# A change to a kernel

A Trainium2 kernel in raw Bass. Each change is traced through the code before it is run; then its result is given, and at the end why.

## The inputs

From the reference program:

~~~python
kernel_name = 'mk_gps_d1_gnn_r8_198a88'
~~~

The reference program's inputs, by name, type and shape:

~~~text
x: float32 [6250, 256]
src: int32 [206250]
dst: int32 [206250]
edge_attr_16: float32 [206250, 16]
L0_gnn_W1: float32 [256, 256]
L0_gnn_b1: float32 [256]
L0_gnn_W2: float32 [256, 256]
L0_gnn_b2: float32 [256]
L0_gnn_eps: float32 [1]
L0_mix_Wq: float32 [256, 256]
L0_mix_Wkv: float32 [512, 256]
L0_mix_Wproj: float32 [256, 256]
L0_mix_bproj: float32 [256]
L0_ffn_W_ih: float32 [1024, 256]
L0_ffn_W_hh: float32 [1024, 256]
L0_ffn_b_ih: float32 [1024]
L0_ffn_b_hh: float32 [1024]
L0_ffn_W_lin: float32 [2, 256]
L0_ffn_b_lin: float32 [2]
L0_ffn_fw_att: float32 [1, 256]
L0_ffn_bw_att: float32 [1, 256]
~~~

## The kernel

This version passes the check below. Parts that the changes do not touch are left out, as marked.

~~~python
from contextlib import ExitStack
import concourse.bass as bass
from concourse import mybir
F32 = mybir.dt.float32
BF16 = mybir.dt.bfloat16
I32 = mybir.dt.int32
ALU = mybir.AluOpType
ACT = mybir.ActivationFunctionType
AX = mybir.AxisListType.X
ds = bass.ds
P = 128
N, D = 6250, 256
E = 206250
TP = 125
NT = N // TP
BN = 250
NB = N // BN
EPS = 1e-5
XCH = 5
XT = NT // XCH
EB = 2048
EJ = EB // P
NS = -(-E // EB)
ETAIL = E - (NS - 1) * EB
WIN = 128
WSHIFT = 7
G4 = 4 * D
LS = 50
CH = N // LS
HC = 2 * CH
TOL2 = float(2.0 ** -16) ** 2
COUNT_FROM_ONE = ("m_mm", "pj_ps", "step_done", "pool_tick", "xt_A", "xt_agg", "pj_act", "h_v", "so_act", "k_v", "q_v",
                  "mix_st", "pass_mm", "pre_st0", "pre_st1", "pre_used0", "pre_used1")
BIG = 12800
def build(nc, a, out):
    x, src, dst = a["x"], a["src"], a["dst"]
    xn_d = nc.dram_tensor("xn_rows", (N + 1, D), F32).ap()
    mix_d = nc.dram_tensor("x_plus_mix", (NB, P, 2 * BN), F32).ap()
    pre_d = nc.dram_tensor("gates_of_x", (LS, P, 4 * HC), F32).ap()
    win_d = nc.dram_tensor("windows", (NS, 2), I32).ap()
    with ExitStack() as ctx:
        def sb(name, cols, dt=F32, parts=P):
            return ctx.enter_context(nc.sbuf_tensor(name, [parts, cols], dt))
        def sem(name):
            return ctx.enter_context(nc.semaphore(name))
# ... lines 46 to 56 left out
        hs = bufB[:, 0:(LS + 1) * HC].rearrange("p (t c j) -> p t c j", c=2, j=CH)
        pre_out = [bufB[:, 256 + v * 4 * HC:256 + (v + 1) * 4 * HC].rearrange("p (g n) -> p g n", g=4) for v in range(2)]
        pre_in = [bufA[:, v * 4 * HC:(v + 1) * 4 * HC].rearrange("p (g n) -> p g n", g=4) for v in range(2)]
# ... lines 60 to 68 left out
        wihv, whhv = (w[:, :].rearrange("p (k o) -> p k o", k=2) for w in (wih, whh))
# ... lines 70 to 77 left out
        ident = sb("ident", P)
        iota_f, pass_off = sb("iota_f", WIN), sb("pass_off", N // WIN + 2)
        ones = sb("ones", P)
# ... lines 81 to 99 left out
        tick = sb("tick", 32)
        ctxb = sb("ctxb", 2 * P)[:, :].rearrange("p (a n) -> p a n", a=2)
        ksb = sb("ksb", 2 * P)[:, :].rearrange("p (a n) -> p a n", a=2)
        worst, good, flag = sb("worst", 1), sb("good", 1), sb("flag", 1, I32)
# ... lines 104 to 120 left out
        tg_c = [scr[:, 512 * v:512 * v + 2 * HC].rearrange("p (a n) -> p a n", a=2) for v in (0, 1)]
        s_if = scr[:, 1024:1024 + 2 * HC].rearrange("p (a n) -> p a n", a=2)
        s_o, th = scr[:, 1536:1536 + HC], scr[:, 1536 + HC:1536 + 2 * HC]
        prod = scr[:, 2048:2048 + 2 * HC].rearrange("p (a n) -> p a n", a=2)
        init_c = scr[:, 2560:2560 + HC].rearrange("p (c j) -> p c j", c=2)
        h_low = scr[:, 2816:2816 + HC].bitcast(BF16).rearrange("p (u c j) -> p u c j", u=2, c=2)
        pre_kept = [[w[:, 0:2 * HC].rearrange("p (g n) -> p g n", g=2) for w in pair] for pair in ((wq, wk), (wv, wp))]
        dif = src_buf[:, G4:G4 + 4 * (CH - 1)].bitcast(F32).rearrange("p (a j) -> p a j", a=4)
        lg0, gsel = [scr[:, v * BN:(v + 1) * BN] for v in range(2)], scr[:, 512:512 + BN]
        suf, res = part[2:4], part[4:6]
        outs = [w[0:TP, :].rearrange("p (t d) -> p t d", d=D) for w in (wq, wk)]
        psum = ctx.enter_context(nc.psum_tensor("psum", [P, 8, 512], F32))
        def bank(b, c=2, w=BN, parts=P):
            return psum[0:parts, b, 0:c * w].rearrange("p (c n) -> p c n", c=c)
        S = {n: sem(n) for n in (
            "ld_edges", "ld_w", "ld_w12", "ld_small", "ld_bias", "src_filled", "ident_ok", "const_ok", "const_v",
            "edge_v", "rel_ok", "win_st", "win_ok", "tr_ps", "tr_sb", "ln_v", "ln_std", "ln_r", "std_act", "eps_v", "xn_ok", "xn_st", "filled",
            "bias_v", "bias_mv", "agg_zero",
            "idx_ok", "pool_tick", "gat0", "gat1", "oh_ok", "pass_mm", "agg_v", "step_done",
            "xr_ld0", "xr_ld1", "xt_ps", "xt_agg", "xt_slot", "xt_A", "k_ps", "k_neg", "k_act", "q_neg", "k_v", "m_mm",
            "ctx_sb", "ctx_z", "ctx_ps", "ctx_v",
            "q_ps", "q_act", "q_v", "nd_ps", "nd_v", "pj_ps", "pj_act", "mix_st", "x2_ld0", "x2_ld1",
            "y1_ps", "y1_act", "mx_ld0", "mx_ld1", "y2_ps", "x1_v", "mean_ps", "xc_v", "sq_act", "var_ps", "var_v", "xs_v",
            "st_v", "g_mm", "i_mm", "f_mm", "o_mm", "si_act", "sf_act", "so_act", "prod_v", "c_v", "th_act", "h_v",
            "sw_d", "sw_v", "cnt_mm", "flag_v", "w_low", "pre_mm", "kept_v", "pre_st0", "pre_st1", "pre_ld0", "pre_ld1", "pre_used0", "pre_used1",
            "pe_swept", "lin_v", "lg_mm", "lg_act", "lg_g", "lg_v", "cum_v", "suf_act", "t_v", "out_mm", "out_act", "out_st0", "out_st1")}
        ld_x = [sem(f"ld_x{q}") for q in range(XCH)]
        groups = []
        for g in range(EJ // 4):
            groups.append(([dst_f[:, (4 * g + j) * P:(4 * g + j + 1) * P] for j in range(4)], NS,
                           relT[:, 4 * g:4 * g + 4, :], "edge"))
# ... lines 152 to 162 left out
        def gnn_schedule(e, step):
            with e.Fori(0, NT // 2) as i:
                for u in range(2):
                    step(2 * i + u, u, "tile", 2 * i + u)
            step(None, None, "context", None)
            with e.Fori(0, (NB - 1) // 2) as i:
                for v in range(2):
                    step(NT + 4 * i + 2 * v, 0, "block", 2 * i + v, v)
                    step(NT + 4 * i + 2 * v + 1, 1, None, None)
            step(NT + 2 * NB - 2, 0, "block", NB - 1, 0)
            for s in range(NT + 2 * NB - 1, NS):
                step(s, s % 2, None, None)
        GATE_ORDER = (2, 0, 1, 3)
        def skewed(e, iteration, stages):
            first = stages + 1
            for i in range(first):
                iteration(i, i % 2)
            pairs = (NB - first) // 2
            with e.Fori(0, pairs) as r:
                for u in range(2):
                    iteration(first + 2 * r + u, (first + u) % 2, inner=True)
            for i in range(first + 2 * pairs, NB + stages - 1):
                iteration(i, i % 2)
# ... lines 186 to 214 left out
            def step(s, u, what, b, v=0):
                if what == "tile":
                    sp.wait_ge(S["m_mm"], 1 + b)
                    sp.dma_start(xr_s[u], xn_d[ds(b * TP, TP), :]).then_inc(S[f"xr_ld{u}"], 16)
                if what == "block":
                    sp.wait_ge(S["pj_ps"], 1 + b)
                    sp.dma_start(x2[v],
                                 x[ds(b * BN, BN), :].rearrange("(t p) d -> p t d", p=TP)).then_inc(S[f"x2_ld{v}"], 16)
                    sp.wait_ge(S["pj_act"], 1 + b + 1)
                    sp.dma_start(mix_d[ds(b, 1), :, :].rearrange("b p n -> p (b n)"),
                                 mixo[:, :]).then_inc(S["mix_st"], 16)
# ... lines 226 to 230 left out
            def tail(i, par, inner=False):
                if inner or i < NB:
                    if inner or i >= 2:
                        sp.wait_ge(S["x1_v"], 2 * (i - 1))
                    sp.dma_start(mixi[par], mix_d[ds(i, 1), :, :].rearrange("b p (c n) -> p (b c) n", c=2)).then_inc(S[f"mx_ld{par}"], 16)
# ... lines 236 to 246 left out
            def store(i, par):
                sp.wait_ge(S["out_act"], i + 1)
                sp.dma_start(out[ds(i * BN, BN), :].rearrange("(t p) d -> p t d", p=TP), outs[par]).then_inc(S[f"out_st{par}"], 16)
# ... lines 250 to 286 left out
            def step(s, u, what, b, v=0):
                if what == "context":
                    return
                first = isinstance(s, int) and s < 2
                if not first:
                    pool.wait_ge(S["step_done"], 1 + s)
                pool.wait_ge(S["pool_tick"], 1 + s)
                pool.tensor_copy(idx[:, u, :], srcT[:, :, ds(s, 1)].rearrange("p j s -> p (j s)")).then_inc(S["idx_ok"], 1)
                pool.wait_ge(S["idx_ok"], s + 1)
                pool.tensor_tensor(tick[0:1, 0:1], ones[0:1, 0:1], ones[0:1, 0:1], ALU.add
                                   ).then_inc(S["pool_tick"], 1)
                for j in range(EJ):
                    pool.indirect_dma_start(out=gath[:, u, j, :], out_offset=None, in_=xn_d,
                                            in_offset=bass.IndirectOffsetOnAxis(ap=idx[:, u, j:j + 1], axis=0)
                                            ).then_inc(S[f"gat{u}"], 16)
# ... lines 302 to 304 left out
                pool.tensor_copy(whb[c], whhv[:, c, :]).then_inc(S["w_low"], 1)
        @block.tensor
        def _(pe):
# ... lines 308 to 432 left out
            def gate_bank(u, m):
                return psum[:, 4 * u + m // 2, (m % 2) * CH:(m % 2 + 1) * CH]
            def project(t, u):
                for g in GATE_ORDER:
                    mm(psum[:, 4 * u + g, 0:HC], bias24[:, :], sel24[:, g * HC:(g + 1) * HC],
                       start=True, stop=False, skip_group_check=True)
                    for m in (2 * g, 2 * g + 1):
                        for c in range(2):
                            last = mm(gate_bank(u, m), wihv[:, c, m * P:(m + 1) * P],
                                      ls_in[:, ds(t, 1), c, :].rearrange("p t j -> p (t j)"),
                                      start=False, stop=False, skip_group_check=True)
                    last.then_inc(S["pre_mm"], 1)
            def put_back(gates, u):
                for g in GATE_ORDER:
                    last = mm(psum[:, 4 * u + g, 0:HC], ident[:, :], gates[g], start=True, stop=False, skip_group_check=True)
                return last
            def recur(weights, h, u, gates, done):
                for m in gates:
                    for c in range(2):
                        last = mm(gate_bank(u, m), weights[c][:, m * P:(m + 1) * P], h[c],
                                  start=False, stop=(c == 1), skip_group_check=True)
                last.then_inc(done, 1)
            def first_step(t, u):
                h = [h_low[:, u, c, :] for c in range(2)]
                pe.wait_ge(S["h_v"], 1 + t)
                pe.wait_ge(S["kept_v"], 4 * t + 1)
                recur(whb, h, u, (4, 5), S["g_mm"])
                pe.wait_ge(S["kept_v"], 4 * t + 2)
                recur(whb, h, u, (0, 1), S["i_mm"])
                pe.wait_ge(S["kept_v"], 4 * t + 3)
                recur(whb, h, u, (2, 3), S["f_mm"])
                pe.wait_ge(S["kept_v"], 4 * t + 4)
                recur(whb, h, u, (6, 7), S["o_mm"])
                pe.wait_ge(S["so_act"], 1 + t)
            kept = [[pre_kept[v][g // 2][:, g % 2, :] for g in range(4)] for v in range(2)]
            back = [[pre_in[v][:, g, :] for g in range(4)] for v in range(2)]
            pe.wait_ge(S["w_low"], 2)
            project(0, 0)
            with pe.Fori(0, LS // 2 - 1) as i:
                for u in range(2):
                    first_step(2 * i + u, u)
                    project(2 * i + u + 1, 1 - u)
            first_step(LS - 2, 0)
            project(LS - 1, 1)
            first_step(LS - 1, 1)
            put_back(kept[0], 0)
            pe.wait_ge(S["st_v"], 7)
            def time_step(done, t, u):
                h = [hs[:, ds(t, 1), c, :].rearrange("p t j -> p (t j)") for c in range(2)]
                weights = [whhv[:, c, :] for c in range(2)]
                pe.wait_ge(S["h_v"], 1 + done)
                recur(weights, h, u, (4, 5), S["g_mm"])
                recur(weights, h, u, (0, 1), S["i_mm"])
                recur(weights, h, u, (2, 3), S["f_mm"])
                recur(weights, h, u, (6, 7), S["o_mm"])
                pe.wait_ge(S["so_act"], 1 + done)
            k_r_, go = pe.alloc_register("pe_sweeps"), pe.alloc_register("pe_go")
            pe.reg_mov(k_r_, 0)
            pe.reg_mov(go, CH)
            with pe.While(lambda: pe.snap(go) > pe.snap(k_r_)):
                kv = pe.snap(k_r_)
                base = pe.snap(kv * LS + LS)
                before = pe.snap(kv * (LS // 2 - 1))
                time_step(base, 0, 0)
                put_back(kept[1], 1)
                with pe.Fori(0, LS // 2 - 1) as i:
                    time_step(pe.snap(base + 2 * i + 1), 2 * i + 1, 1)
                    pe.wait_ge(S["pre_ld0"], 16 * (before + i) + 16)
                    put_back(back[0], 0).then_inc(S["pre_used0"], 1)
                    time_step(pe.snap(base + 2 * i + 2), 2 * i + 2, 0)
                    pe.wait_ge(S["pre_ld1"], 16 * (before + i) + 16)
                    put_back(back[1], 1).then_inc(S["pre_used1"], 1)
                time_step(pe.snap(base + LS - 1), LS - 1, 1)
                put_back(kept[0], 0)
                pe.wait_ge(S["sw_v"], kv + 1)
                mm(psum[0:1, 4, 0:1], good[:, :], ones[:, 0:1], start=True, stop=True).then_inc(S["cnt_mm"], 1)
                pe.wait_ge(S["flag_v"], kv + 1)
                pe.reg_add(k_r_, kv, 1)
                pe.reg_mov(go, pe.value_load(flag[0:1, 0:1], min_val=0, max_val=CH))
            mm(psum[0:1, 5, 0:1], ones[:, 0:1], ones[:, 0:1], start=True, stop=True).then_inc(S["pe_swept"], 1)
            pe.wait_ge(S["lin_v"], 1)
            def logits(i, par, first):
                if not first:
                    pe.wait_ge(S["lg_g"], i - 1)
                for l in range(2):
                    for k in range(2):
                        last = mm(psum[:, 6 + par, l * BN:(l + 1) * BN], lin_rep[:, 2 * l + k, :],
                                  hs[:, ds(2 * i + 1, 2), k, :], start=(k == 0), stop=(k == 1))
                last.then_inc(S["lg_mm"], 1)
# ... lines 522 to 527 left out
            def rows(i, par, first):
                pe.wait_ge(S["t_v"], 4 * i + 4)
                if not first:
                    pe.wait_ge(S["out_act"], i - 1)
                for t in range(2):
                    for c in range(2):
                        last = pe.transpose(psum[0:TP, par, t * D + c * P:t * D + (c + 1) * P],
                                            res[par][:, c, t * TP:(t + 1) * TP], ident[:, :])
                last.then_inc(S["out_mm"], 1)
# ... lines 537 to 543 left out
        def _(act):
            fn = act.activation
            act.wait_ge(S["eps_v"], 1)
            for n, (blocks, rows, to, kind) in enumerate(groups):
# ... lines 548 to 552 left out
                act.wait_ge(S["tr_ps"], n + 1)
                fn(to, psum[:, 4 + n % 4, :].rearrange("p (j n) -> p j n", j=4)[:, :, 0:rows], ACT.Copy).then_inc(S["tr_sb"], 1)
            act.wait_ge(S["ld_small"], 128)
            def elu_parts(e, r, z, negated, done, b):
                fn(e, z, ACT.Relu, scale=-1.0).then_inc(S[negated], 1)
                fn(r, z, ACT.Relu)
                act.wait_ge(S[negated], b + 1)
                fn(e, e, ACT.Exp, scale=-1.0).then_inc(S[done], 1)
            def step(s, u, what, b, v=0):
                if what == "tile":
                    act.wait_ge(S["xt_ps"], b + 1)
                    act.wait_ge(S["xt_agg"], 1 + b)
                    fn(xt_s[u], bank(2 + u, 2, TP), ACT.Copy).then_inc(S["xt_slot"], 1)
                    act.wait_ge(S["xt_slot"], b + 1)
                    fn(xnT[:, :, ds(b * TP, TP)], xt_s[u], ACT.Copy).then_inc(S["xt_A"], 1)
                    act.wait_ge(S["k_ps"], b + 1)
                    act.wait_ge(S["k_v"], 1 + b)
                    elu_parts(k_e, k_r, psum[0:TP, 4 + u, 0:D], "k_neg", "k_act", b)
                if what == "block":
                    act.wait_ge(S["q_ps"], b + 1)
                    act.wait_ge(S["q_v"], 1 + b)
                    elu_parts(part[0], part[1], bank(2), "q_neg", "q_act", b)
                    act.wait_ge(S["pj_ps"], 1 + b + 1)
                    act.wait_ge(S["mix_st"], 1 + b * 16)
                    for m in range(2):
                        last = fn(mixo[:, m * BN:(m + 1) * BN], bank(5)[:, m, :], ACT.Identity, bias=bpc[:, m:m + 1])
                    last.then_inc(S["pj_act"], 1)
            gnn_schedule(act, step)
            def tail(i, par, inner=False):
                ok = lambda s: inner or 0 <= i - s < NB
                if ok(0):
# ... lines 584 to 586 left out
                    for m in range(2):
                        fn(y1[par][:, m, :], bank(par)[:, m, :], ACT.Relu, bias=b1c[:, m:m + 1]).then_inc(S["y1_act"], 1)
                if ok(2):
                    b, q = i - 2, par
                    act.wait_ge(S["xc_v"], b + 1)
                    if inner or b >= 2:
                        act.wait_ge(S["var_ps"], b - 1)
                    fn(sq[q], xc[q], ACT.Square).then_inc(S["sq_act"], 1)
                if ok(3):
                    b, q = i - 3, 1 - par
                    act.wait_ge(S["var_ps"], b + 1)
                    if inner or b >= 2:
                        act.wait_ge(S["var_v"], b - 1)
                    fn(sd[q], psum[:, 6 + q, 0:BN], ACT.Sqrt, bias=eps_ln[:, :]).then_inc(S["std_act"], 1)
            skewed(act, tail, 4)
            act.wait_ge(S["st_v"], 4)
            def time_step(now, u):
                act.wait_ge(S["g_mm"], now)
                fn(tg_c[u][:, 0, :], psum[:, 4 * u + 2, 0:HC], ACT.Tanh)
                act.wait_ge(S["i_mm"], now)
                fn(s_if[:, 0, :], psum[:, 4 * u, 0:HC], ACT.Sigmoid).then_inc(S["si_act"], 1)
                act.wait_ge(S["f_mm"], now)
                fn(s_if[:, 1, :], psum[:, 4 * u + 1, 0:HC], ACT.Sigmoid).then_inc(S["sf_act"], 1)
                act.wait_ge(S["o_mm"], now)
                fn(s_o[:, :], psum[:, 4 * u + 3, 0:HC], ACT.Sigmoid).then_inc(S["so_act"], 1)
                act.wait_ge(S["c_v"], now)
                fn(th[:, :], tg_c[1 - u][:, 1, :], ACT.Tanh).then_inc(S["th_act"], 1)
            with act.Fori(0, LS // 2) as i:
                for u in range(2):
                    time_step(act.snap(2 * i + u + 1), u)
            for v in range(2):
                act.wait_ge(S[f"pre_st{v}"], 1 + 16 * (LS // 2 - 1))
            act.wait_ge(S["kept_v"], 4 * LS)
            k_r_, go = act.alloc_register("act_sweeps"), act.alloc_register("act_go")
            act.reg_mov(k_r_, 0)
            act.reg_mov(go, CH)
            with act.While(lambda: act.snap(go) > act.snap(k_r_)):
                kv = act.snap(k_r_)
                base = act.snap(kv * LS + LS)
                before = act.snap(kv * (LS // 2 - 1))
                with act.Fori(0, LS // 2 - 1) as i:
                    for u in range(2):
                        time_step(act.snap(base + 2 * i + u + 1), u)
                        act.wait_ge(S[f"pre_used{u}"], 1 + before + i)
                        act.dma_start(pre_in[u].rearrange("p g n -> p (g n)"),
                                      pre_d[ds(2 * i + u + 2, 1), :, :].rearrange("t p n -> (t p) n")).then_inc(S[f"pre_ld{u}"], 16)
                for u in range(2):
                    time_step(act.snap(base + LS - 1 + u), u)
                act.wait_ge(S["flag_v"], kv + 1)
                act.reg_add(k_r_, kv, 1)
                act.reg_mov(go, act.value_load(flag[0:1, 0:1], min_val=0, max_val=CH))
            def logits(i, par, first):
                act.wait_ge(S["lg_mm"], i + 1)
                if not first:
                    act.wait_ge(S["lg_g"], i - 1)
                fn(lg0[par], psum[:, 6 + par, 0:BN], ACT.Identity, bias=blc[:, 0:1]).then_inc(S["lg_act"], 1)
            logits(0, 0, True)
            logits(1, 1, True)
# ... lines 645 to 649 left out
            def suffix(i, par):
                if not isinstance(i, int) or i >= 2:
                    act.wait_ge(S["t_v"], 4 * i - 4)
                for c in range(2):
                    last = fn(suf[par][:, c, :], cum[:, c, ds(i * BN + 1, BN)], ACT.Identity, bias=tbw[:, c:c + 1],
                              scale=nbw[:, c:c + 1])
                last.then_inc(S["suf_act"], 1)
            def rows_out(i, par):
                act.wait_ge(S["out_mm"], i + 1)
                if not isinstance(i, int) or i >= 2:
                    act.wait_ge(S[f"out_st{par}"], 8 * (i - par))
                fn(outs[par], psum[0:TP, par, :].rearrange("p (t d) -> p t d", t=2), ACT.Copy).then_inc(S["out_act"], 1)
            suffix(0, 0)
            for i in (1, 2):
# ... lines 664 to 669 left out
            rows_out(NB - 1, (NB - 1) % 2)
        @block.vector
        def _(dve):
            tt, ts, stt = dve.tensor_tensor, dve.tensor_scalar, dve.scalar_tensor_tensor
            dve.memset(eps_ln[:, :], EPS).then_inc(S["eps_v"], 1)
            for c, n in enumerate(COUNT_FROM_ONE, 8):
                dve.memset(tick[0:1, c:c + 1], 0.0).then_inc(S[n], 1)
            dve.memset(src_i[96:NS, :], N).then_inc(S["src_filled"], 1)
            dve.memset(ident[:, :], 0.0).then_inc(S["filled"], 1)
            dve.memset(sel24[0:8, :], 0.0).then_inc(S["filled"], 1)
            dve.memset(ones[:, :], 1.0)
            dve.memset(zrow, 0.0).then_inc(S["filled"], 1)
            dve.wait_ge(S["ld_edges"], 80)
# ... lines 683 to 687 left out
            dve.tensor_copy(win_i[0:NS, 0:1], mn[0:NS, :]).then_inc(S["edge_v"], 1)
            tt(win_i[0:NS, 2:3], mx[0:NS, :], mn[0:NS, :], ALU.subtract).then_inc(S["edge_v"], 1)
            dve.wait_ge(S["edge_v"], 4)
            ts(win_i[0:NS, 3:4], win_i[0:NS, 2:3], WSHIFT, None, ALU.arith_shift_right).then_inc(S["edge_v"], 1)
            ts(dst_f, dst_f, mn[0:NS, 0:1], None, ALU.subtract).then_inc(S["rel_ok"], 1)
            dve.wait_ge(S["edge_v"], 5)
            ts(win_i[0:NS, 1:2], win_i[0:NS, 3:4], 1.0, None, ALU.add).then_inc(S["edge_v"], 1)
            dve.tensor_copy(src_f, src_i).then_inc(S["rel_ok"], 1)
            def row_stats(q):
                dve.wait_ge(ld_x[q], 16)
                for t in range(XT):
                    last = dve.bn_stats(stats[0:TP, 6 * t:6 * t + 6], x_rows[:, q * XT + t, :])
                last.then_inc(S["ln_v"], 1)
                dve.wait_ge(S["ln_v"], 2 * q + 1)
                for t in range(XT):
                    last = dve.bn_aggr(mv[q % 2][0:TP, 2 * t:2 * t + 2], stats[0:TP, 6 * t:6 * t + 6])
                last.then_inc(S["ln_v"], 1)
                dve.wait_ge(S["ln_v"], 2 * q + 2)
            def row_norm(q):
                dve.wait_ge(S["ln_std"], q + 1)
                dve.reciprocal(rstd[q % 2][0:TP, :], rstd[q % 2][0:TP, :]).then_inc(S["ln_r"], 1)
                dve.wait_ge(S["ln_r"], q + 1)
                for t in range(XT):
                    last = ts(x_rows[:, q * XT + t, :], x_rows[:, q * XT + t, :], mv[q % 2][0:TP, 2 * t:2 * t + 1],
                              rstd[q % 2][0:TP, t:t + 1], ALU.subtract, ALU.mult)
                last.then_inc(S["xn_ok"], 1)
                dve.wait_ge(S["xn_ok"], q + 1)
# ... lines 715 to 746 left out
            def step(s, u, what, b, v=0):
                if what == "context":
                    dve.wait_ge(S["m_mm"], 1 + NT)
                    dve.tensor_copy(MT[:, :], psum[:, 6, :]).then_inc(S["ctx_sb"], 1)
                    dve.tensor_copy(ksum[:, :], psum[:, 7, 0:D]).then_inc(S["ctx_sb"], 1)
                    dve.memset(ctxb[:, :, :], 0.0).then_inc(S["ctx_z"], 1)
                    dve.memset(ksb[:, :, :], 0.0).then_inc(S["ctx_z"], 1)
                    dve.wait_ge(S["ctx_z"], 2)
                    dve.wait_ge(S["ctx_ps"], 1)
                    for h in range(2):
                        for g in range(4):
                            q = slice(32 * g, 32 * g + 32)
                            dve.tensor_copy(ctxb[q, h, q], psum[q, 2, h * P + 32 * g:h * P + 32 * g + 32])
                            last = dve.tensor_copy(ksb[q, h, q], psum[q, 3, h * P + 32 * g:h * P + 32 * g + 32])
                    last.then_inc(S["ctx_v"], 1)
                    return
                base = dve.value_load(win_row[0:1, ds(s * 2, 1)], min_val=0, max_val=N - 1)
                n = dve.value_load(win_row[0:1, ds(s * 2 + 1, 1)], min_val=1, max_val=NT)
                p0 = dve.snap(passes)
                with dve.Fori(0, n) as k:
                    dve.wait_ge(S["pass_mm"], 1 + p0 + k)
                    stt(onehot, relT[:, :, ds(s, 1)].broadcast_to([P, EJ, WIN]), pass_off[:, ds(k, 1)],
                        iota_f[:, :].unsqueeze(1).broadcast_to([P, EJ, WIN]), ALU.subtract, ALU.is_equal).then_inc(S["oh_ok"], 1)
                    dve.wait_ge(S["pass_mm"], 1 + p0 + k + 1)
                    at = nc.s_assert_within(base + k * WIN, 0, N - 1,
                                            skip_runtime_bounds_check_because="it is at most the largest of dst")
                    w = agg[:, :, ds(at, WIN)]
                    tt(w, psum[:, 0, 0:2 * WIN].rearrange("p (c w) -> p c w", c=2), w, ALU.add).then_inc(S["agg_v"], 1)
                    dve.wait_ge(S["agg_v"], p0 + k + 1)
                dve.reg_add(passes, p0, n)
                dve.wait_ge(S["step_done"], 1 + s + 1)
                dve.memset(tick[0:1, 2:3], 0.0).then_inc(S["step_done"], 1)
                if what == "tile":
                    dve.wait_ge(S["xt_slot"], b + 1)
                    w = agg[:, :, ds(b * TP, TP)]
                    stt(w, xt_s[u], eps1, w, ALU.mult, ALU.add).then_inc(S["xt_agg"], 1)
                    dve.wait_ge(S["k_act"], b + 1)
                    tt(k_s[u], k_e, k_r, ALU.add).then_inc(S["k_v"], 1)
                    dve.wait_ge(S["xt_agg"], 1 + b + 2)
                if what == "block":
                    dve.wait_ge(S["q_act"], b + 1)
                    dve.wait_ge(S["mix_st"], 1 + b * 16)
                    tt(part[2], part[0], part[1], ALU.add).then_inc(S["q_v"], 1)
                    dve.wait_ge(S["nd_ps"], b + 1)
                    ts(rec, bank(4), 1e-6, None, ALU.max).then_inc(S["nd_v"], 1)
                    dve.wait_ge(S["nd_v"], 3 * b + 1)
                    dve.reciprocal(rec, rec).then_inc(S["nd_v"], 1)
                    dve.wait_ge(S["nd_v"], 3 * b + 2)
                    tt(part[3], bank(3), rec, ALU.mult).then_inc(S["nd_v"], 1)
# ... lines 796 to 828 left out
            dve.wait_ge(S["y1_ps"], NB)
            dve.memset(hs[:, 0, :, :], 0.0).then_inc(S["st_v"], 1)
            dve.wait_ge(S["xs_v"], NB)
            dve.wait_ge(S["var_ps"], NB)
            dve.wait_ge(S["var_ps"], NB)
            dve.memset(init_c[:, :, :], 0.0).then_inc(S["st_v"], 1)
            dve.memset(tg_c[0][:, 1, :], 0.0).then_inc(S["st_v"], 1)
            dve.memset(h_low[:, 0, :, :], 0.0).then_inc(S["st_v"], 1)
            dve.wait_ge(S["st_v"], 4)
            def time_step(now, u, h, gate_o, tanh_c):
                dve.wait_ge(S["si_act"], now)
                tt(prod[:, 0, :], s_if[:, 0, :], tg_c[u][:, 0, :], ALU.mult)
                dve.wait_ge(S["sf_act"], now)
                tt(prod[:, 1, :], s_if[:, 1, :], tg_c[u][:, 1, :], ALU.mult).then_inc(S["prod_v"], 1)
                dve.wait_ge(S["prod_v"], now)
                tt(tg_c[1 - u][:, 1, :], prod[:, 0, :], prod[:, 1, :], ALU.add).then_inc(S["c_v"], 1)
                dve.wait_ge(S["th_act"], now)
                tt(h, gate_o, tanh_c, ALU.mult).then_inc(S["h_v"], 1)
            def keep(t, u, to):
                for j, g in enumerate(GATE_ORDER):
                    dve.wait_ge(S["pre_mm"], 4 * t + j + 1)
                    dve.tensor_copy(to[g], psum[:, 4 * u + g, 0:HC]).then_inc(S["kept_v"], 1)
            def first_step(t, u):
                time_step(t + 1, u, h_low[:, 1 - u, :, :].rearrange("p c j -> p (c j)"), s_o[:, :], th[:, :])
# ... lines 853 to 862 left out
            with dve.Fori(2, LS // 2) as i:
                for v in range(2):
                    dve.wait_ge(S[f"pre_st{v}"], 1 + 16 * (i - 1))
                    keep(2 * i + v, v, to_store[v])
                    first_step(2 * i + v, v)
            dve.wait_ge(S["h_v"], 1 + LS)
            cN = tg_c[0][:, 1, :].rearrange("p (c j) -> p c j", c=2)
            dve.tensor_copy(init_c[:, :, 1:CH], cN[:, :, 0:CH - 1]).then_inc(S["st_v"], 1)
            dve.tensor_copy(hs[:, 0, :, 1:CH], h_low[:, 0, :, 0:CH - 1]).then_inc(S["st_v"], 1)
            dve.wait_ge(S["st_v"], 6)
            dve.tensor_copy(cN, init_c[:, :, :]).then_inc(S["st_v"], 1)
            dve.wait_ge(S["st_v"], 7)
            for v in range(2):
                dve.wait_ge(S[f"pre_st{v}"], 1 + 16 * (LS // 2 - 1))
            k_r_, go = dve.alloc_register("dve_sweeps"), dve.alloc_register("dve_go")
            dve.reg_mov(k_r_, 0)
            dve.reg_mov(go, CH)
            with dve.While(lambda: dve.snap(go) > dve.snap(k_r_)):
                kv = dve.snap(k_r_)
                base = dve.snap(kv * LS + LS)
                with dve.Fori(0, LS // 2) as i:
                    for u in range(2):
                        now = dve.snap(base + 2 * i + u + 1)
                        time_step(now, u, hs[:, ds(2 * i + u + 1, 1), :, :].rearrange("p t c j -> p (t c j)"), s_o[:, :], th[:, :])
                dve.wait_ge(S["h_v"], 1 + base + LS)
                cN = tg_c[0][:, 1, :].rearrange("p (c j) -> p c j", c=2)
                tt(dif[:, 0:2, :], hs[:, LS, :, 0:CH - 1], hs[:, 0, :, 1:CH], ALU.subtract)
                tt(dif[:, 2:4, :], cN[:, :, 0:CH - 1], init_c[:, :, 1:CH], ALU.subtract).then_inc(S["sw_d"], 1)
                dve.wait_ge(S["sw_d"], kv * 6 + 1)
                tt(dif[:, :, :], dif[:, :, :], dif[:, :, :], ALU.mult).then_inc(S["sw_d"], 1)
                dve.tensor_copy(init_c[:, :, 1:CH], cN[:, :, 0:CH - 1]).then_inc(S["sw_d"], 1)
                dve.tensor_copy(hs[:, 0, :, 1:CH], hs[:, LS, :, 0:CH - 1]).then_inc(S["sw_d"], 1)
                dve.wait_ge(S["sw_d"], kv * 6 + 4)
                dve.tensor_reduce(worst[:, :], dif[:, :, :].rearrange("p a j -> p (a j)"), AX, ALU.max).then_inc(S["sw_d"], 1)
                dve.tensor_copy(cN, init_c[:, :, :]).then_inc(S["sw_d"], 1)
                dve.wait_ge(S["sw_d"], kv * 6 + 6)
                ts(good[:, :], worst[:, :], TOL2, None, ALU.is_le).then_inc(S["sw_v"], 1)
                dve.wait_ge(S["cnt_mm"], kv + 1)
                ts(flag[0:1, :], psum[0:1, 4, 0:1], P - 0.5, float(CH), ALU.is_lt, ALU.mult).then_inc(S["flag_v"], 1)
                dve.wait_ge(S["flag_v"], kv + 1)
                dve.reg_add(k_r_, kv, 1)
                dve.reg_mov(go, dve.value_load(flag[0:1, 0:1], min_val=0, max_val=CH))
            dve.wait_ge(S["pe_swept"], 1)
            dve.tensor_copy(lin_rep, lin_c[:, :].unsqueeze(2).broadcast_to([P, 4, P])).then_inc(S["lin_v"], 1)
            dve.memset(cum[:, :, 0:1], 0.0).then_inc(S["cum_v"], 1)
            def gate(i, par, first):
                dve.wait_ge(S["lg_act"], i + 1)
                stt(gsel[:, :], psum[:, 6 + par, BN:2 * BN], blc[:, 1:2], lg0[par], ALU.add, ALU.is_gt).then_inc(S["lg_g"], 1)
                dve.wait_ge(S["lg_g"], i + 1)
                for c in range(2):
                    last = tt(cum[:, c, 1:N + 1].rearrange("p (j t) -> p t j", t=LS)[:, ds(2 * i, 2), :],
                              hs[:, ds(2 * i + 1, 2), c, :], gsel[:, :].rearrange("p (t j) -> p t j", t=2), ALU.mult)
                last.then_inc(S["lg_v"], 1)
                dve.wait_ge(S["lg_v"], i + 1)
# ... lines 917 to 920 left out
            for c in range(2):
                dve.tensor_tensor_scan(cum[:, c, 1:N + 1], ones[:, 0:1].broadcast_to([P, N]), cum[:, c, 1:N + 1], 0.0,
                                       ALU.mult, ALU.add).then_inc(S["cum_v"], 1)
            dve.wait_ge(S["cum_v"], 3)
            for c in range(2):
                ts(tbw[:, c:c + 1], cum[:, c, N:N + 1], bwc[:, c:c + 1], None, ALU.mult).then_inc(S["cum_v"], 1)
            def results(i, par, first):
                if not first:
# ... lines 929 to 935 left out
                for c in range(2):
                    stt(res[par][:, c, :], cum[:, c, ds(i * BN, BN)], fwc[:, c:c + 1], res[par][:, c, :],
                        ALU.mult, ALU.add).then_inc(S["t_v"], 1)
                dve.wait_ge(S["t_v"], 4 * i + 3)
                dve.wait_ge(S["suf_act"], i + 1)
                tt(res[par], res[par], suf[par], ALU.add).then_inc(S["t_v"], 1)
            results(0, 0, True)
            results(1, 1, True)
# ... lines 944 to 947 left out
_INS = ["x", "src", "dst", "L0_gnn_W1", "L0_gnn_b1", "L0_gnn_W2", "L0_gnn_b2", "L0_gnn_eps",
        "L0_mix_Wq", "L0_mix_Wkv", "L0_mix_Wproj", "L0_mix_bproj", "L0_ffn_W_ih", "L0_ffn_W_hh", "L0_ffn_b_ih",
        "L0_ffn_b_hh", "L0_ffn_W_lin", "L0_ffn_b_lin", "L0_ffn_fw_att", "L0_ffn_bw_att"]
def kernel(**inputs):
# ... lines 952 to 957 left out
    for name in _INS:
        v = _np.ascontiguousarray(inputs[name])
        arrays[f"in_{name}_dram"] = v
        aps[name] = nc.dram_tensor(f"in_{name}_dram", v.shape, _mybir.dt.from_np(v.dtype), kind="ExternalInput").ap()
    out = nc.dram_tensor("out_0_dram", (N, D), _mybir.dt.float32, kind="ExternalOutput").ap()
# ... lines 963 to 966 left out
~~~

## The check

Each version is built for the chip and then run in the instruction-level simulator with its race detector on. The run must end, and the outputs must be finite and agree with the reference within bounds. A version can fail by a data race, a semaphore race, a deadlock, NaN or inf, wrong values, a read of memory that it has not written, or a refusal by the build. The simulator fills memory that was never written with NaN and refuses most reads of bytes that still belong to an earlier tile.

## Change 1, to the kernel above

~~~diff
--- before.py
+++ after.py
@@ -30,7 +30,7 @@
 HC = 2 * CH
 TOL2 = float(2.0 ** -16) ** 2
 COUNT_FROM_ONE = ("m_mm", "pj_ps", "step_done", "pool_tick", "xt_A", "xt_agg", "pj_act", "h_v", "so_act", "k_v", "q_v",
-                  "mix_st", "pass_mm", "pre_st0", "pre_st1", "pre_used0", "pre_used1")
+                  "mix_st", "pass_mm", "pre_st0", "pre_st1", "hh_v")
 BIG = 12800
 def build(nc, a, out):
     x, src, dst = a["x"], a["src"], a["dst"]
@@ -130,6 +130,12 @@
         suf, res = part[2:4], part[4:6]
         outs = [w[0:TP, :].rearrange("p (t d) -> p t d", d=D) for w in (wq, wk)]
         psum = ctx.enter_context(nc.psum_tensor("psum", [P, 8, 512], F32))
+        def half(t, m):
+            return t[:, :, m * CH:(m + 1) * CH]
+        def half_gates(u, m, pair):
+            return psum[:, 4 * u + 2 * pair + m, 0:HC].rearrange("p (g j) -> p g j", g=2)
+        def fill_to(u, pair):
+            return psum[:, 4 * u + 2 * pair:4 * u + 2 * pair + 2, 0:HC].rearrange("p m (g j) -> p m g j", g=2)
         def bank(b, c=2, w=BN, parts=P):
             return psum[0:parts, b, 0:c * w].rearrange("p (c n) -> p c n", c=c)
         S = {n: sem(n) for n in (
@@ -142,7 +148,8 @@
             "q_ps", "q_act", "q_v", "nd_ps", "nd_v", "pj_ps", "pj_act", "mix_st", "x2_ld0", "x2_ld1",
             "y1_ps", "y1_act", "mx_ld0", "mx_ld1", "y2_ps", "x1_v", "mean_ps", "xc_v", "sq_act", "var_ps", "var_v", "xs_v",
             "st_v", "g_mm", "i_mm", "f_mm", "o_mm", "si_act", "sf_act", "so_act", "prod_v", "c_v", "th_act", "h_v",
-            "sw_d", "sw_v", "cnt_mm", "flag_v", "w_low", "pre_mm", "kept_v", "pre_st0", "pre_st1", "pre_ld0", "pre_ld1", "pre_used0", "pre_used1",
+            "sw_d", "sw_v", "cnt_mm", "cnt_z", "flag_v", "w_low", "pre_mm", "kept_v", "pre_st0", "pre_st1", "pre_ld0", "pre_ld1",
+            "hg_mm", "hif_mm", "ho_mm", "hif_act", "hc_v", "hth_act", "hh_v", "fill_a", "fill_d",
             "pe_swept", "lin_v", "lg_mm", "lg_act", "lg_g", "lg_v", "cum_v", "suf_act", "t_v", "out_mm", "out_act", "out_st0", "out_st1")}
         ld_x = [sem(f"ld_x{q}") for q in range(XCH)]
         groups = []
@@ -173,6 +180,7 @@
             for s in range(NT + 2 * NB - 1, NS):
                 step(s, s % 2, None, None)
         GATE_ORDER = (2, 0, 1, 3)
+        HALF_ORDER = (2, 1, 0, 3)
         def skewed(e, iteration, stages):
             first = stages + 1
             for i in range(first):
@@ -442,10 +450,6 @@
                                       ls_in[:, ds(t, 1), c, :].rearrange("p t j -> p (t j)"),
                                       start=False, stop=False, skip_group_check=True)
                     last.then_inc(S["pre_mm"], 1)
-            def put_back(gates, u):
-                for g in GATE_ORDER:
-                    last = mm(psum[:, 4 * u + g, 0:HC], ident[:, :], gates[g], start=True, stop=False, skip_group_check=True)
-                return last
             def recur(weights, h, u, gates, done):
                 for m in gates:
                     for c in range(2):
@@ -464,8 +468,6 @@
                 pe.wait_ge(S["kept_v"], 4 * t + 4)
                 recur(whb, h, u, (6, 7), S["o_mm"])
                 pe.wait_ge(S["so_act"], 1 + t)
-            kept = [[pre_kept[v][g // 2][:, g % 2, :] for g in range(4)] for v in range(2)]
-            back = [[pre_in[v][:, g, :] for g in range(4)] for v in range(2)]
             pe.wait_ge(S["w_low"], 2)
             project(0, 0)
             with pe.Fori(0, LS // 2 - 1) as i:
@@ -475,37 +477,44 @@
             first_step(LS - 2, 0)
             project(LS - 1, 1)
             first_step(LS - 1, 1)
-            put_back(kept[0], 0)
             pe.wait_ge(S["st_v"], 7)
+            def half_mm(u, m, gate, k, h):
+                slot = {0: (1, 0), 1: (1, 1), 2: (0, 0), 3: (0, 1)}[gate]
+                return mm(half_gates(u, m, slot[0])[:, slot[1], :], whhv[:, k, (2 * gate + m) * P:(2 * gate + m + 1) * P], h,
+                          start=False, stop=(k == 1), skip_group_check=True)
             def time_step(done, t, u):
                 h = [hs[:, ds(t, 1), c, :].rearrange("p t j -> p (t j)") for c in range(2)]
-                weights = [whhv[:, c, :] for c in range(2)]
-                pe.wait_ge(S["h_v"], 1 + done)
-                recur(weights, h, u, (4, 5), S["g_mm"])
-                recur(weights, h, u, (0, 1), S["i_mm"])
-                recur(weights, h, u, (2, 3), S["f_mm"])
-                recur(weights, h, u, (6, 7), S["o_mm"])
-                pe.wait_ge(S["so_act"], 1 + done)
+                pe.wait_ge(S["fill_a"], done + 1)
+                pe.wait_ge(S["fill_d"], done + 1)
+                pe.wait_ge(S["hh_v"], 2 * done + 1)
+                for g in HALF_ORDER:
+                    half_mm(u, 0, g, 0, h[0])
+                for g in HALF_ORDER[0:2]:
+                    half_mm(u, 1, g, 0, h[0])
+                pe.wait_ge(S["hh_v"], 2 * done + 2)
+                half_mm(u, 0, 2, 1, h[1]).then_inc(S["hg_mm"], 1)
+                half_mm(u, 0, 1, 1, h[1])
+                half_mm(u, 0, 0, 1, h[1]).then_inc(S["hif_mm"], 1)
+                half_mm(u, 0, 3, 1, h[1]).then_inc(S["ho_mm"], 1)
+                for g in HALF_ORDER[2:4]:
+                    half_mm(u, 1, g, 0, h[0])
+                half_mm(u, 1, 2, 1, h[1]).then_inc(S["hg_mm"], 1)
+                half_mm(u, 1, 1, 1, h[1])
+                half_mm(u, 1, 0, 1, h[1]).then_inc(S["hif_mm"], 1)
+                half_mm(u, 1, 3, 1, h[1]).then_inc(S["ho_mm"], 1)
             k_r_, go = pe.alloc_register("pe_sweeps"), pe.alloc_register("pe_go")
             pe.reg_mov(k_r_, 0)
             pe.reg_mov(go, CH)
             with pe.While(lambda: pe.snap(go) > pe.snap(k_r_)):
                 kv = pe.snap(k_r_)
-                base = pe.snap(kv * LS + LS)
-                before = pe.snap(kv * (LS // 2 - 1))
-                time_step(base, 0, 0)
-                put_back(kept[1], 1)
-                with pe.Fori(0, LS // 2 - 1) as i:
-                    time_step(pe.snap(base + 2 * i + 1), 2 * i + 1, 1)
-                    pe.wait_ge(S["pre_ld0"], 16 * (before + i) + 16)
-                    put_back(back[0], 0).then_inc(S["pre_used0"], 1)
-                    time_step(pe.snap(base + 2 * i + 2), 2 * i + 2, 0)
-                    pe.wait_ge(S["pre_ld1"], 16 * (before + i) + 16)
-                    put_back(back[1], 1).then_inc(S["pre_used1"], 1)
-                time_step(pe.snap(base + LS - 1), LS - 1, 1)
-                put_back(kept[0], 0)
+                base = pe.snap(kv * LS)
+                with pe.Fori(0, LS // 2) as i:
+                    for u in range(2):
+                        time_step(pe.snap(base + 2 * i + u), 2 * i + u, u)
                 pe.wait_ge(S["sw_v"], kv + 1)
-                mm(psum[0:1, 4, 0:1], good[:, :], ones[:, 0:1], start=True, stop=True).then_inc(S["cnt_mm"], 1)
+                pe.wait_ge(S["cnt_z"], kv + 1)
+                mm(psum[0:1, 6, 400:401], good[:, :], ones[:, 0:1], start=False, stop=True,
+                   skip_group_check=True).then_inc(S["cnt_mm"], 1)
                 pe.wait_ge(S["flag_v"], kv + 1)
                 pe.reg_add(k_r_, kv, 1)
                 pe.reg_mov(go, pe.value_load(flag[0:1, 0:1], min_val=0, max_val=CH))
@@ -617,21 +626,66 @@
             for v in range(2):
                 act.wait_ge(S[f"pre_st{v}"], 1 + 16 * (LS // 2 - 1))
             act.wait_ge(S["kept_v"], 4 * LS)
+            def fill(u, gates):
+                fn(fill_to(u, 0), gates[1].rearrange("p g (m j) -> p m g j", m=2), ACT.Copy).then_inc(S["fill_a"], 1)
+            def half_step(done, u, m):
+                n = 2 * done + m + 1
+                act.wait_ge(S["hg_mm"], n)
+                fn(tg_c[u][:, 0, m * CH:(m + 1) * CH], half_gates(u, m, 0)[:, 0, :], ACT.Tanh)
+            def rest(done, u, m):
+                n = 2 * done + m + 1
+                act.wait_ge(S["hif_mm"], n)
+                fn(half(s_if, m), half_gates(u, m, 1), ACT.Sigmoid).then_inc(S["hif_act"], 1)
+                act.wait_ge(S["ho_mm"], n)
+                fn(s_o[:, m * CH:(m + 1) * CH], half_gates(u, m, 0)[:, 1, :], ACT.Sigmoid)
+            def tanh_cell(done, u, m):
+                act.wait_ge(S["hc_v"], 2 * done + m + 1)
+                fn(th[:, m * CH:(m + 1) * CH], tg_c[1 - u][:, 1, m * CH:(m + 1) * CH], ACT.Tanh).then_inc(S["hth_act"], 1)
+            def sweep_step(done, u):
+                half_step(done, u, 0)
+                rest(done, u, 0)
+                half_step(done, u, 1)
+                tanh_cell(done, u, 0)
+                rest(done, u, 1)
+                tanh_cell(done, u, 1)
+            def fetch(done, t, u):
+                act.wait_ge(S["fill_a"], done + 1)
+                act.wait_ge(S["fill_d"], done + 1)
+                act.dma_start(pre_in[u].rearrange("p g n -> p (g n)"),
+                              pre_d[ds(t + 2, 1), :, :].rearrange("t p n -> (t p) n")).then_inc(S[f"pre_ld{u}"], 16)
+            kept = [[w[:, :, :] for w in pre_kept[v]] for v in range(2)]
+            loaded = [[pre_in[v][:, 0:2, :], pre_in[v][:, 2:4, :]] for v in range(2)]
+            fill(0, kept[0])
             k_r_, go = act.alloc_register("act_sweeps"), act.alloc_register("act_go")
             act.reg_mov(k_r_, 0)
             act.reg_mov(go, CH)
             with act.While(lambda: act.snap(go) > act.snap(k_r_)):
                 kv = act.snap(k_r_)
-                base = act.snap(kv * LS + LS)
+                base = act.snap(kv * LS)
                 before = act.snap(kv * (LS // 2 - 1))
-                with act.Fori(0, LS // 2 - 1) as i:
-                    for u in range(2):
-                        time_step(act.snap(base + 2 * i + u + 1), u)
-                        act.wait_ge(S[f"pre_used{u}"], 1 + before + i)
-                        act.dma_start(pre_in[u].rearrange("p g n -> p (g n)"),
-                                      pre_d[ds(2 * i + u + 2, 1), :, :].rearrange("t p n -> (t p) n")).then_inc(S[f"pre_ld{u}"], 16)
-                for u in range(2):
-                    time_step(act.snap(base + LS - 1 + u), u)
+                fetch(base, 0, 0)
+                fill(1, kept[1])
+                sweep_step(base, 0)
+                with act.Fori(0, LS // 2 - 2) as i:
+                    for u in (1, 0):
+                        t = 2 * i + 2 - u
+                        done = act.snap(base + t)
+                        fetch(done, t, u)
+                        act.wait_ge(S[f"pre_ld{1 - u}"], 16 * (before + i) + 16)
+                        fill(1 - u, loaded[1 - u])
+                        sweep_step(done, u)
+                done = act.snap(base + LS - 3)
+                fetch(done, LS - 3, 1)
+                act.wait_ge(S["pre_ld0"], 16 * before + 16 * (LS // 2 - 1))
+                fill(0, loaded[0])
+                sweep_step(done, 1)
+                done = act.snap(base + LS - 2)
+                act.wait_ge(S["pre_ld1"], 16 * before + 16 * (LS // 2 - 1))
+                fill(1, loaded[1])
+                sweep_step(done, 0)
+                done = act.snap(base + LS - 1)
+                fill(0, kept[0])
+                sweep_step(done, 1)
                 act.wait_ge(S["flag_v"], kv + 1)
                 act.reg_add(k_r_, kv, 1)
                 act.reg_mov(go, act.value_load(flag[0:1, 0:1], min_val=0, max_val=CH))
@@ -673,7 +727,7 @@
             tt, ts, stt = dve.tensor_tensor, dve.tensor_scalar, dve.scalar_tensor_tensor
             dve.memset(eps_ln[:, :], EPS).then_inc(S["eps_v"], 1)
             for c, n in enumerate(COUNT_FROM_ONE, 8):
-                dve.memset(tick[0:1, c:c + 1], 0.0).then_inc(S[n], 1)
+                dve.memset(tick[0:1, c:c + 1], 0.0).then_inc(S[n], 2 if n == "hh_v" else 1)
             dve.memset(src_i[96:NS, :], N).then_inc(S["src_filled"], 1)
             dve.memset(ident[:, :], 0.0).then_inc(S["filled"], 1)
             dve.memset(sel24[0:8, :], 0.0).then_inc(S["filled"], 1)
@@ -874,17 +928,42 @@
             dve.wait_ge(S["st_v"], 7)
             for v in range(2):
                 dve.wait_ge(S[f"pre_st{v}"], 1 + 16 * (LS // 2 - 1))
+            def fill(u, gates):
+                dve.tensor_copy(fill_to(u, 1), gates[0].rearrange("p g (m j) -> p m g j", m=2)).then_inc(S["fill_d"], 1)
+            def half_step(done, t, u, m):
+                n = 2 * done + m + 1
+                cut = slice(m * CH, (m + 1) * CH)
+                dve.wait_ge(S["hif_act"], n)
+                tt(half(prod, m), half(s_if, m), half(tg_c[u], m), ALU.mult).then_inc(S["prod_v"], 1)
+                dve.wait_ge(S["prod_v"], LS + n)
+                tt(tg_c[1 - u][:, 1, cut], prod[:, 0, cut], prod[:, 1, cut], ALU.add).then_inc(S["hc_v"], 1)
+                dve.wait_ge(S["hth_act"], n)
+                tt(hs[:, ds(t + 1, 1), m, :].rearrange("p t j -> p (t j)"), s_o[:, cut], th[:, cut], ALU.mult).then_inc(S["hh_v"], 1)
+            def sweep_step(done, t, u):
+                half_step(done, t, u, 0)
+                half_step(done, t, u, 1)
+            kept = [[w[:, :, :] for w in pre_kept[v]] for v in range(2)]
+            loaded = [[pre_in[v][:, 0:2, :], pre_in[v][:, 2:4, :]] for v in range(2)]
+            fill(0, kept[0])
+            dve.memset(psum[0:1, 6, 400:401], 0.0).then_inc(S["cnt_z"], 1)
             k_r_, go = dve.alloc_register("dve_sweeps"), dve.alloc_register("dve_go")
             dve.reg_mov(k_r_, 0)
             dve.reg_mov(go, CH)
             with dve.While(lambda: dve.snap(go) > dve.snap(k_r_)):
                 kv = dve.snap(k_r_)
-                base = dve.snap(kv * LS + LS)
-                with dve.Fori(0, LS // 2) as i:
-                    for u in range(2):
-                        now = dve.snap(base + 2 * i + u + 1)
-                        time_step(now, u, hs[:, ds(2 * i + u + 1, 1), :, :].rearrange("p t c j -> p (t c j)"), s_o[:, :], th[:, :])
-                dve.wait_ge(S["h_v"], 1 + base + LS)
+                base = dve.snap(kv * LS)
+                before = dve.snap(kv * (LS // 2 - 1))
+                fill(1, kept[1])
+                sweep_step(base, 0, 0)
+                with dve.Fori(0, LS // 2 - 1) as i:
+                    for u in (1, 0):
+                        t = 2 * i + 2 - u
+                        dve.wait_ge(S[f"pre_ld{1 - u}"], 16 * (before + i) + 16)
+                        fill(1 - u, loaded[1 - u])
+                        sweep_step(dve.snap(base + t), t, u)
+                fill(0, kept[0])
+                sweep_step(dve.snap(base + LS - 1), LS - 1, 1)
+                dve.wait_ge(S["hh_v"], 2 * base + (2 + 2 * LS))
                 cN = tg_c[0][:, 1, :].rearrange("p (c j) -> p c j", c=2)
                 tt(dif[:, 0:2, :], hs[:, LS, :, 0:CH - 1], hs[:, 0, :, 1:CH], ALU.subtract)
                 tt(dif[:, 2:4, :], cN[:, :, 0:CH - 1], init_c[:, :, 1:CH], ALU.subtract).then_inc(S["sw_d"], 1)
@@ -898,8 +977,9 @@
                 dve.wait_ge(S["sw_d"], kv * 6 + 6)
                 ts(good[:, :], worst[:, :], TOL2, None, ALU.is_le).then_inc(S["sw_v"], 1)
                 dve.wait_ge(S["cnt_mm"], kv + 1)
-                ts(flag[0:1, :], psum[0:1, 4, 0:1], P - 0.5, float(CH), ALU.is_lt, ALU.mult).then_inc(S["flag_v"], 1)
+                ts(flag[0:1, :], psum[0:1, 6, 400:401], P - 0.5, float(CH), ALU.is_lt, ALU.mult).then_inc(S["flag_v"], 1)
                 dve.wait_ge(S["flag_v"], kv + 1)
+                dve.memset(psum[0:1, 6, 400:401], 0.0).then_inc(S["cnt_z"], 1)
                 dve.reg_add(k_r_, kv, 1)
                 dve.reg_mov(go, dve.value_load(flag[0:1, 0:1], min_val=0, max_val=CH))
             dve.wait_ge(S["pe_swept"], 1)
~~~

### Trace

1. Hunks.
- `COUNT_FROM_ONE` drops `pre_used0/1` and gains `hh_v`.
- New views `half`, `half_gates` (bank 4u+2·pair+m, columns 0:250 as 2×125), `fill_to` (two banks).
- Semaphores: ten added, two removed. `HALF_ORDER` added.
- PE: `put_back`, `kept`, `back` removed; `half_mm` and a new `time_step`; `base = kv*50`; the count matmul moves to bank 6, column 400, `start=False`.
- ACT: `fill`, `half_step`, `rest`, `tanh_cell`, `fetch`, new sweep loop.
- DVE: `hh_v` starts at 2; `fill`, `half_step`, memsets of bank 6 column 400, new loop.

2. Layout. HC = 250, CH = 125. `slot` sends gates 2 (g) and 3 (o) to pair 0, gates 0 (i) and 1 (f) to pair 1.
- Bank 4u+m: g in columns 0:125, o in 125:250.
- Bank 4u+2+m: i in 0:125, f in 125:250.
- ACT copies `gates[1]` (gates 2, 3) to pair 0; DVE copies `gates[0]` to pair 1. Both sides are `p m g j`, fp32, three free dims.
- The weight column `(2*gate+m)*P` equals the old index in `recur`.
The mapping agrees. The destinations of `keep` for t = 0, 1 are left out.

3. Do the engine-written seeds survive `start=False`? The Trainium skill, "PSUM — Partial Sum Buffer", says ACT and DVE writes leave the written-bits alone, a matmul without the first flag adds where the bit is set, and the last flag changes nothing. `project` opens each bank with `start=True` over `0:HC` on 128 partitions, so columns 0:250 of all eight banks are set afterwards. No `start=True` remains inside the sweep, so the seeds are added to. Column 400 is zeroed before each count (`cnt_z` reaches kv+1), so add and overwrite give the same count.

4. Counts.
- `fill_a`, `fill_d`: one fill before the loop, then the fill for step done+1 is issued ahead of step done. PE step 0 needs 1, step 1 needs 2, step 49 needs 50; the closing `fill(0, kept[0])` gives 51 for step 50.
- `hh_v`: 2 at start, +2 per step. Step 0 waits 1, 2; step 1 waits 3, 4; step 49 waits 99, 100. The final DVE wait is `2*base + 102` = 2 + 2·(base+50).
- `prod_v`: 50 from the first sweep, hence `LS + n`.
- `hg_mm`, `hif_mm`, `ho_mm`, `hif_act`, `hc_v`, `hth_act`: two per step, n = 2·done+m+1.
Every wait value is reached. ACT waits on `hg_mm` for m=1 before `tanh_cell(…,0)`, and PE reaches that increment needing only step done−1. No cycle appears.

5. Loads. ACT fetches at t=0, then i = 0..22 give t = 1..46, then t=47: 24 per parity, equal to the step of `before`.
- t=1 waits `pre_ld0` ≥ 16 (fetch at t=0); t=2 waits `pre_ld1` ≥ 16 (fetch at t=1).
- t=47 waits `pre_ld0` ≥ 384; t=48 waits `pre_ld1` ≥ 384. DVE's i=23 gives the same two values.
Can a fetch overwrite `pre_in[u]` under a reader? The fetch at t=2 waits `fill_a`, `fill_d` ≥ 3, the two fills that read `pre_in[0]`. DVE's fill follows its own `pre_ld0` wait, so one DMA is in flight per semaphore. Closed by those two waits.

6. First fills. ACT writes banks 0, 1 after `kept_v` ≥ 200 and after its `c_v` waits, which follow `si_act` and `sf_act`. DVE writes banks 2, 3, 6, 7 after `th_act` ≥ 50; the ScalarE queue is strict FIFO per the same PSUM page, so the gate reads precede that tanh. Among the removed waits were `h_v`, `so_act`, `pre_ld*` on PE and `pre_used*` on ACT; `hh_v`, the fill waits and step 5 replace them, `so_act` is taken up in step 9.

7. Banks 4u+2+m (i, f). PE writes f, then `half_mm(u, 0, 0, 1, h[1]).then_inc(S["hif_mm"], 1)`. No later matmul of the step touches bank 4u+2; for m=1 the `hif_mm` matmul is likewise the last write to 4u+3. ACT reads after `hif_mm`; DVE refills in the next step, after both `hif_act` waits. One engine at a time.

8. Banks 4u+m (g, o). Step 0, u=0, PE order:
- `half_mm(u, 0, 2, 1, h[1]).then_inc(S["hg_mm"], 1)`: bank 0, columns 0:125.
- f and i: bank 2.
- `half_mm(u, 0, 3, 1, h[1]).then_inc(S["ho_mm"], 1)`: bank 0, columns 125:250.
ACT: `act.wait_ge(S["hg_mm"], n)`, then the Tanh reads `half_gates(u, m, 0)[:, 0, :]`, bank 0, columns 0:125, 128 partitions.
Does anything order that read with the o matmul? The Tanh waits only on `hg_mm`, raised three matmuls before the o write ends. PE has no wait between the two matmuls, and the Tanh increments nothing. The `ho_mm` wait comes later, in `rest`. The PSUM page says a TensorE write and a ScalarE read on one bank × quadrant collide even at disjoint columns, and asks for guarding by bank. In the old layout g had bank 4u+2 and o bank 4u+3. The same pattern repeats for m=1 in bank 1, and in banks 4, 5 for u=1. The pair is unordered in every step, first at done = 0.

9. ACT refill of banks 4u, 4u+1 in the next step. The last read is the o Sigmoid for m=1, without increment; `hc_v` follows `hif_act`, which precedes it. Only queue order and one intervening Tanh separate the read from the fill's write. Both are on the FIFO ScalarE queue; the Trainium skill does not say whether a same-engine write after read needs a semaphore. A possible second fault, first met at done = 1.

10. SBUF state.
- `s_if`, `s_o`, `th`, `tg_c[u][:,0]` are rewritten after `hg_mm`/`hif_mm`, which follow `hh_v` ≥ 2·done+2, so DVE's reads of step done−1 are finished.
- The cell half that DVE wrote is read next step after `hc_v` → `hth_act`.
- `s_o` half m is written before `tanh_cell(…, m)` in ACT order.
- `hs[:,0]` is read after `st_v` ≥ 7, later after `flag_v`.
These hold.

11. Bank 6, column 400. The count matmul waits `sw_v`, after all of step 49. The memset follows the `flag_v` wait; ACT next touches bank 6 after `hif_mm` of step base+1, behind `fill_d`. `logits` waits `lin_v`, issued after the last memset. No overlap.

12. Weighing. Layout, bits and counts agree, and no deadlock shows. The missing order of step 8 exists on every schedule and is met at the first step of the second sweep; step 9 is only possible and later. The remaining doubt is whether the check reports an unordered pair at disjoint columns; values would otherwise be right. The forecast is a PSUM bank conflict between the g Tanh and the o matmul in bank 0.

Verdict before the run: it fails with a data race (chance of passing: 24 in 100).

### Result

The version failed with a data race.

~~~text
PsumBankConflict: PSUM bank conflict (core 0): Activation READ(psum) and the earlier PE WRITE(psum) both use PSUM bank 0, partitions 0-31, and nothing orders them: the earlier instruction is PE instruction #6178 and engine Activation is only synchronized with PE instructions through #6175.
Prior Instruction I-2213 :  PE Matmult out=[dt.float32@psum_set+125:[[4096, 128], [1, 125]]] in=[dt.float32@bufB_set:R[PE_tmp_2208][[12800, 128], [1, 125]], dt.float32@whh_set+1792:[[2048, 128], [1, 128]]] start_tensor_calc=False stop_tensor_calc=True tile_size=(128, 128) tile_position=(0, 0)  update:S[ho_mm]++1
Current Instruction I-2704 : ACT Activation wait:S[hg_mm]>=R[Activation_tmp_2701] out=[dt.float32@scr_set:[[3072, 128], [1, 125]]] in=[dt.float32@psum_set:[[4096, 128], [1, 125]], 0, 1, 0] func=ActivationFunctionType.Tanh 
~~~

## Trying a fix

Step 8 names the fault: I-2704 is its g Tanh, I-2213 its o matmul at `psum_set+125`, bank 0. Activation knows PE through #6175, while o is #6178, three later. For both halves, o must be written before the g matmul that raises `hg_mm`.

~~~diff
--- before.py
+++ after.py
@@ -493,14 +493,14 @@
                     half_mm(u, 1, g, 0, h[0])
                 pe.wait_ge(S["hh_v"], 2 * done + 2)
+                half_mm(u, 0, 3, 1, h[1]).then_inc(S["ho_mm"], 1)
                 half_mm(u, 0, 2, 1, h[1]).then_inc(S["hg_mm"], 1)
                 half_mm(u, 0, 1, 1, h[1])
                 half_mm(u, 0, 0, 1, h[1]).then_inc(S["hif_mm"], 1)
-                half_mm(u, 0, 3, 1, h[1]).then_inc(S["ho_mm"], 1)
                 for g in HALF_ORDER[2:4]:
                     half_mm(u, 1, g, 0, h[0])
+                half_mm(u, 1, 3, 1, h[1]).then_inc(S["ho_mm"], 1)
                 half_mm(u, 1, 2, 1, h[1]).then_inc(S["hg_mm"], 1)
                 half_mm(u, 1, 1, 1, h[1])
                 half_mm(u, 1, 0, 1, h[1]).then_inc(S["hif_mm"], 1)
-                half_mm(u, 1, 3, 1, h[1]).then_inc(S["ho_mm"], 1)
             k_r_, go = pe.alloc_register("pe_sweeps"), pe.alloc_register("pe_go")
             pe.reg_mov(k_r_, 0)
~~~

After the move, the g matmul is the last write of its bank in the step, so `hg_mm` covers both gates before the Tanh. Each semaphore still rises twice per step, and `ho_mm` merely rises earlier. The last write to an i and f bank still raises `hif_mm`. What remains is a fault hidden behind the first, such as step 9's refill after a read on one queue, or left-out lines; passing is likelier. Chance of passing: 84 in 100.

The patched version failed with a data race.

~~~text
RaceCondition: Single-core race (core 0)
WRITE(psum) without proper synchronization with prior op READ(psum) which is Activation instruction #760, but this WRITE is only synchronized with Activation instructions through #759.
Prior Instruction I-2718 : ACT Activation wait:S[ho_mm]>=R[Activation_tmp_2709] out=[dt.float32@scr_set+1661:[[3072, 128], [1, 125]]] in=[dt.float32@psum_set+637:[[4096, 128], [1, 125]], 0, 1, 0] func=ActivationFunctionType.Sigmoid 
Current Instruction I-2752 : ACT Activation wait:S[pre_ld0]>=R[Activation_tmp_2749] out=[dt.float32@psum_set:[[4096, 128], [512, 2], [1, 250]]] in=[dt.float32@bufA_set+500:[[12800, 128], [125, 2], [250, 2], [1, 125]], 0, 1, 0] func=ActivationFunctionType.Copy  update:S[fill_a]++1
~~~

### A second try, on top of the first

The bank conflict of the first try is gone; a second fault it hid, the one step 9 suspected, now shows. I-2718, Activation #760, is the o Sigmoid of half 1: scr+1661 is 1536+125, psum+637 is bank 1, column 125. I-2752 is `fill(0, loaded[0])`, which overwrites banks 0 and 1 for the following step. Before it, Activation is known complete only through #759. The `hc_v` wait of the last `tanh_cell` leads back through `hif_act`, raised before the o Sigmoid, which raises nothing; queue order does not satisfy the check. The new `fill` on the activation queue set this off. A repair must wait on a completion after that Sigmoid: `hth_act` of half 1. Ending `sweep_step` with it covers the refills of both parities.

~~~diff
--- before.py
+++ after.py
@@ -649,4 +649,5 @@
                 rest(done, u, 1)
                 tanh_cell(done, u, 1)
+                act.wait_ge(S["hth_act"], 2 * done + 2)
             def fetch(done, t, u):
                 act.wait_ge(S["fill_a"], done + 1)
~~~

`hth_act` starts at 0 and rises twice per sweep step, so 2·done+2 is exactly its value after the last tanh, which follows the o Sigmoid in queue order. The tanh needs no later fill or fetch, so no cycle arises. Increments that DVE's waits do not count still follow in queue order. DVE's own refills already sit behind `hif_act`. What could still fail is a third hidden race at the end of a sweep; passing is likelier. Chance of passing: 86 in 100.

The patched version passed the check.

The run confirms that both faults are cured under the check; the patched version was not run on a chip. The patch gives up the g Tanh beside the o matmul of its half, and `fetch` now follows the last tanh; a wait before each `fill` would spare it. "must be written before" is too strong: the Tanh could wait on `ho_mm`. "A repair must wait on a completion after that Sigmoid" likewise: the Sigmoid could raise a semaphore.

## Why change 1 failed

The Trainium skill, "PSUM — Partial Sum Buffer", guards a bank × quadrant even for disjoint columns. Before the change g and o had separate banks. On a chip the overlap depends on timing (not run); where it occurs, that page gives a collision error and mostly wrong read data.

The second rule, shown by the run: the check asks that the completion of a PSUM read be ordered before a write over it by the same engine. The run does not show whether a chip would meet this second fault. Before, `put_back` on PE refilled the gates, behind the `so_act` wait.

The trace in hindsight. Step 8 decided the first failure, and the result settles the doubt of step 12: the check reports an unordered pair at disjoint columns. Step 9 named the second fault, and the second run confirms it at the refill for the following step: queue order and one intervening Tanh were not enough for the check. Step 2 rested on left-out lines for the `keep` destinations; the patched version passed with that mapping.

To carry over. When a change packs several matmul outputs into one PSUM bank, check that each ScalarE or VectorE read is ordered, by a wait on either side, with every matmul writing that bank × quadrant, not only with the one writing its columns. When it also moves the refill to the reading engine, check that a completion wait covers the last read.
